# A change to a kernel

A Trainium2 kernel in raw Bass. Each change is traced through the code before it is run; then its result is given, and at the end why.

## The inputs

From the reference program:

~~~python
kernel_name = 'mk_adj_ffn_d1_adj_r2_e6e06a'
~~~

The reference program's inputs, by name, type and shape:

~~~text
x: float32 [128, 64, 128]
adj: float32 [128, 64, 64]
L0_gnn_epsilon: float32 []
L0_gnn_W1: float32 [128, 512]
L0_gnn_b1: float32 [512]
L0_gnn_rms_weight: float32 [512]
L0_gnn_W2: float32 [512, 128]
L0_gnn_b2: float32 [128]
L0_ffn_Wg: float32 [128, 8]
L0_ffn_bg: float32 [8]
L0_ffn_W1: float32 [8, 128, 512]
L0_ffn_b1: float32 [8, 512]
L0_ffn_W2: float32 [8, 512, 128]
L0_ffn_b2: float32 [8, 128]
~~~

## The kernel

This version passes the check below. Parts that the changes do not touch are left out, as marked.

~~~python
from contextlib import ExitStack
import numpy as np
import concourse.bass as bass
from concourse import mybir
F32 = mybir.dt.float32
BF16 = mybir.dt.bfloat16
I32 = mybir.dt.int32
U32 = mybir.dt.uint32
ALU = mybir.AluOpType
ACT = mybir.ActivationFunctionType
AX = mybir.AxisListType
P = 128
JT = 4
GROUP = JT * P
SLOTS = 128
TOP_K = 2
RING = 16
BLOCKS = 4
LN_EPS = 1e-5
RMS_EPS = 1e-6
EARLY_GROUPS = 12
STATS_FROM = 5
TOKEN, WEIGHT, MEAN, RSTD, X2 = 0, 1, 3, 4, 5
WID = X2 + P
class Chain:
    def __init__(self, engine, sem):
        self.engine, self.sem, self.n = engine, sem, 0
    def link(self, instruction):
        self.n += 1
        instruction.then_inc(self.sem, 1)
        self.engine.wait_ge(self.sem, self.n)
def moe_gnn(nc, x, x_t, adj_t, epsilon, g_w1, g_b1, vectors, g_w2, g_b2, f_wg, f_bg, f_w1, f_w2, f_b2, out):
    T, D = out.shape
    H = g_w1.shape[1]
    E = f_wg.shape[1]
    NODES = 64
    C = H // P
    G = T // GROUP
    KE = TOP_K * E
    ZW = P + E
    PAY = X2 + ZW
    REGION = T + SLOTS
    DUMMY = E * REGION
    TILES = (T + E * (SLOTS - 1)) // SLOTS
    NT = TOP_K * TILES
    EARLY = (EARLY_GROUPS * GROUP - E * (SLOTS - 1)) // SLOTS
    BLOCK = 2 * C * P + C + P
    OB1, OB2, OW2 = C * P, C * P + C, C * P + C + P
    NV = vectors.shape[0]
    GRW, GB2, FB1 = 0, C, C + 1
    XT_RING, ADJ_RING = 4, 8
    AHEAD = 4
    assert EARLY >= RING + KE and D == P and C == 4 and G > 8 and SLOTS == P
    with ExitStack() as ctx:
        def sb(name, shape, dt=F32):
            return ctx.enter_context(nc.sbuf_tensor(name, shape, dt))
        def sem(name):
            return ctx.enter_context(nc.semaphore(name))
        rows = [nc.dram_tensor(f"dispatched_rows{k}", (DUMMY + SLOTS, WID), F32).ap() for k in range(TOP_K)]
        ident = sb("ident", [P, P])
        eps_ident = sb("eps_ident", [P, P])
        ones = sb("ones", [P, P])
        minus_ones = sb("minus_ones", [P, P])
        ones_bf = sb("ones_bf", [P, P], BF16)
        before = sb("before", [P, P], BF16)
# ... lines 66 to 71 left out
        eps_col = sb("eps_col", [P, 1])
# ... lines 73 to 75 left out
        w2e = sb("w2e", [P, C, ZW])
# ... lines 77 to 84 left out
        spare = block_w[:].rearrange("p b w -> p (b w)")
# ... lines 86 to 90 left out
        adj_in = sb("adj_in", [P, ADJ_RING, JT, NODES])
        adj_blocks = sb("adj_blocks", [P, 4, JT, P])
# ... lines 93 to 145 left out
        ps = ctx.enter_context(nc.psum_tensor("ps", [P, 8, 512], F32))
        H_BANKS, X2_BANK, AGG_BANK, QR_BANK, SM_BANK = 3, 3, 5, 6, 7
        MS, PR, TO = 0, 64, 192
        LAST_GATE, LAST_RANKS, LAST_FIRSTS = 9, 9, 11
        SECONDS_FROM = 3
        SECONDS_LEFT = 3 * (G + 1 - SECONDS_FROM)
        TURN_BANK, Y_BANK, FH_BANKS = 5, X2_BANK, 3
        x_loaded = [sem(f"x_loaded{g}") for g in range(G)]
        adj_loaded = [sem(f"adj_loaded{g}") for g in range(G)]
        xt_loaded = [sem(f"xt_loaded{g}") for g in range(G)]
        w1_loaded = sem("w1_loaded")
        b1_loaded = sem("b1_loaded")
        eps_loaded = sem("eps_loaded")
        gate_loaded = sem("gate_loaded")
        w2_loaded = sem("w2_loaded")
        experts_loaded = sem("experts_loaded")
        pool_consts = sem("pool_consts")
        setup_pe = sem("setup_pe")
        setup_act = sem("setup_act")
        setup_dve = sem("setup_dve")
        eps_chain = sem("eps_chain")
        ln1_chain = sem("ln1_chain")
        var1_ready = sem("var1_ready")
        rstd_stored = sem("rstd_stored")
        rstd1_ready = sem("rstd1_ready")
        xn_ready = sem("xn_ready")
        adj_ready = sem("adj_ready")
        agg_done = sem("agg_done")
        agg_copied = sem("agg_copied")
        q_done = sem("q_done")
        prod_ready = sem("prod_ready")
        ms_done = sem("ms_done")
        ms_ready = sem("ms_ready")
        rrms_ready = sem("rrms_ready")
        powers_ready = sem("powers_ready")
        spread_done = sem("spread_done")
        agg_r_ready = sem("agg_r_ready")
# ... lines 183 to 213 left out
        y_ready = sem("y_ready")
        added = [sem(f"added{r}") for r in range(RING)]
        def q_bank(g):
            return 1 if g == 1 else QR_BANK
        def live(g):
            return 0 <= g < G
        def after(engine, semaphore, value):
            if value >= 1:
                engine.wait_ge(semaphore, value)
        def cols(g):
            return slice(g * JT, (g + 1) * JT)
        def mean_sq_of(g):
            return powers_in[:, g - 1, 0, :] if g else mean_sq0[:]
        def rrms_of(g, j):
            return powers[:, g - 1, 0, j:j + 1] if g else rrms0[:, j:j + 1]
        def expert_of(engine, i):
            if i < EARLY:
                place = early_expert[i:i + 1, 0:1]
            elif i < TILES:
                place = expert_tab[i - EARLY:i - EARLY + 1, 0:1]
            else:
                place = expert_tab[i - TILES:i - TILES + 1, 1:2]
            return engine.value_load(place, min_val=0, max_val=(E - 1) * BLOCK)
        def row_of(engine, i):
            if i < EARLY:
                place = early_row[i:i + 1, 0:1]
            elif i < TILES:
                place = row_tab[i - EARLY:i - EARLY + 1, 0:1]
            else:
                place = row_tab[i - TILES:i - TILES + 1, 1:2]
            return engine.value_load(place, min_val=0, max_val=DUMMY)
        block = ctx.enter_context(nc.Block())
        @block.sync
        def _(sp):
            def load_x(g):
                sp.dma_start(xs[:, cols(g), :], x[:, cols(g), :]).then_inc(x_loaded[g], 16)
            def load_adj(g):
                sp.dma_start(adj_in[:, g % ADJ_RING, :, :], adj_t[:, cols(g), :]).then_inc(adj_loaded[g], 16)
            def load_xt(g):
                sp.dma_start(xs_t[:, g % XT_RING, :],
                             x_t[:, g * GROUP:(g + 1) * GROUP]).then_inc(xt_loaded[g], 16)
            load_x(0)
            load_adj(0)
            sp.wait_ge(x_loaded[0], 16)
            for g in range(1, G):
                load_x(g)
# ... lines 260 to 263 left out
            for e in range(E):
                blk = experts[:, e * BLOCK:(e + 1) * BLOCK]
                sp.dma_start(blk[:, 0:H], f_w1[e]).then_inc(experts_loaded, 16)
                sp.dma_start(blk[:, OW2:BLOCK].rearrange("p (c d) -> p c d", c=C),
                             f_w2[e].rearrange("(c p) d -> p c d", p=P)).then_inc(experts_loaded, 16)
                sp.dma_start(blk[:, OB2:OB2 + P],
                             f_b2[e:e + 1, :].to_broadcast([P, P])).then_inc(experts_loaded, 16)
            for g in range(XT_RING, G):
                if g + XT_RING < G:
                    sp.wait_ge(adj_ready, g + XT_RING - ADJ_RING + 1)
                    load_adj(g + XT_RING)
                sp.wait_ge(l2_done, g - XT_RING + 1)
                load_xt(g)
            sp.wait_ge(pool_consts, 5)
            for k in range(TOP_K):
                sp.dma_start(rows[k][DUMMY:DUMMY + SLOTS, :], pad_rows[:]).then_inc(padded, 16)
            def pad(g):
                end = sp.value_load(region_end[0:1, g:g + 1], min_val=0, max_val=DUMMY - SLOTS)
                sp.dma_start(rows[g // E][bass.ds(end, SLOTS), :], pad_rows[:]).then_inc(padded, 16)
            def load_slots(i):
                r = i % RING
                if i >= RING:
                    sp.wait_ge(added[r], 16 * (i // RING))
                first = row_of(sp, i)
                sp.dma_start(slot_rows[:, r, :],
                             rows[i // TILES][bass.ds(first, SLOTS), :]).then_inc(slots_loaded[r], 16)
            sp.wait_ge(early_table_ready, 1)
            sp.wait_ge(early_dispatched, 16 * JT * EARLY_GROUPS)
            for i in range(RING):
                if i < 4:
                    sp.wait_ge((h_done, h_done, prefix_done, l2_done)[i],
                               (C * (G - 2) + 1, C * (G - 1), G - 2, G - 1)[i])
                elif i < 6:
                    sp.wait_ge(h_done, (C * (G - 1) + 1, C * G)[i - 4])
                else:
                    sp.wait_ge(slots_normed, i - 5)
                load_slots(i)
            for i in range(RING, EARLY):
                load_slots(i)
                if i == EARLY - KE:
                    sp.wait_ge(ends_ready, 1)
                if i >= EARLY - KE:
                    pad(i - (EARLY - KE))
            sp.wait_ge(tables_ready, 1)
            sp.wait_ge(padded, 16 * (KE + TOP_K))
            sp.wait_ge(late_dispatched, 16 * JT * (G - EARLY_GROUPS))
            for i in range(EARLY, TILES):
                load_slots(i)
            sp.wait_ge(second_dispatched, 16 * JT * G)
            for i in range(TILES, NT):
                load_slots(i)
            for r in range(RING):
                sp.wait_ge(added[r], 16 * len(range(r, NT, RING)))
        @block.gpsimd
        def _(pool):
            pool.memset(ident[:], 0.0).then_inc(pool_consts, 1)
            pool.memset(ones[:], 1.0)
            pool.memset(minus_ones[:], -1.0)
            pool.memset(neg_half[:], -0.5)
            pool.wait_ge(pool_consts, 1)
            pool.affine_select(out=ident[:], in_=ident[:], compare_op=ALU.not_equal, fill=1.0,
                               base=0, pattern=[[-1, P]], channel_multiplier=1).then_inc(pool_consts, 1)
            pool.memset(before[:], 0.0).then_inc(pool_consts, 1)
            pool.memset(ones_bf[:], 1.0)
            pool.memset(pad_rows[:], 0.0)
            pool.iota(expert_no[:], [[1, E]], base=0, channel_multiplier=0,
                      allow_small_or_imprecise_dtypes=True)
            pool.wait_ge(pool_consts, 3)
            pool.affine_select(out=before[:], in_=before[:], compare_op=ALU.is_ge, fill=1.0,
                               base=0, pattern=[[-1, P]], channel_multiplier=1).then_inc(pool_consts, 1)
            def pow_ln1(g):
                pool.wait_ge(var1_ready, g + 1)
                pool.tensor_tensor(rstd1[:, cols(g)], var1[:, cols(g)], neg_half[:, 0:JT],
                                   ALU.pow).then_inc(rstd1_ready, 1)
            def pow_rms0():
                pool.wait_ge(ms_ready, 1)
                pool.tensor_tensor(rrms0[:], mean_sq0[:], neg_half[:, 0:JT], ALU.pow).then_inc(rrms_ready, 1)
            def pow_step(s):
                first = 0 if live(s + 1) else 1
                last = 1 if s == 0 else 3 if live(s + STATS_FROM - 1) else 2
                if first == 0:
                    pool.wait_ge(ms_ready, s + 2)
                if last > 1:
                    pool.wait_ge(var2_ready, s)
                if last > 2:
                    pool.wait_ge(var1_ready, s + STATS_FROM)
                pool.tensor_tensor(powers[:, s, first:last, :], powers_in[:, s, first:last, :],
                                   neg_half[:, 0:(last - first) * JT].rearrange("p (a j) -> p a j", j=JT),
                                   ALU.pow).then_inc(powers_ready, 1)
            def dispatch(g, j, k):
                if k == 1:
                    signal = second_dispatched
                else:
                    signal = early_dispatched if g < EARLY_GROUPS else late_dispatched
                pool.wait_ge(rows_ready, g + 1)
                pool.wait_ge(rstd_stored, g + 1)
                pool.indirect_dma_start(
                    rows[k], bass.IndirectOffsetOnAxis(row_idx[:, g, j * TOP_K + k:j * TOP_K + k + 1], 0),
                    payload[:, g * JT + j, 0:WID], None).then_inc(signal, 16)
            def second(n):
                dispatch(n // JT, n % JT, 1)
            def write_tile(i):
                r = i % RING
                pool.wait_ge(y_ready, i + 1)
                token = bass.IndirectOffsetOnAxis(slot_rows[:, r, TOKEN:TOKEN + 1].bitcast(I32), 0)
                if i < TILES:
                    pool.indirect_dma_start(out, token, y_out[:, r, :], None, bounds_check=T - 1,
                                            oob_is_err=False).then_inc(added[r], 16)
                else:
                    pool.indirect_dma_start(out, token, y_out[:, r, :], None, bounds_check=T - 1,
                                            oob_is_err=False, compute_op=ALU.add).then_inc(added[r], 16)
            pow_ln1(0)
            pow_ln1(1)
            pool.iota(tile_no[:], [[1, 1]], base=0, channel_multiplier=1,
                      allow_small_or_imprecise_dtypes=True)
            pool.memset(pad_rows[:, TOKEN:TOKEN + 1].bitcast(I32), T)
            pool.iota(payload[:, :, TOKEN].bitcast(I32), [[P, G * JT]], base=0,
                      channel_multiplier=1).then_inc(pool_consts, 1)
            pow_rms0()
            pow_ln1(2)
            pow_step(0)
            pow_ln1(3)
            pow_ln1(4)
            for s in range(1, G + 1):
                if s < G:
                    pow_step(s)
                if live(s - 2):
                    dispatch(s - 2, 0, 0)
                    dispatch(s - 2, 1, 0)
# ... lines 393 to 402 left out
            for i in range(NT):
                if LAST_FIRSTS <= i < LAST_FIRSTS + JT:
                    dispatch(G - 1, i - LAST_FIRSTS, 0)
                n = SECONDS_LEFT + (i - 1) // 5 * 2 + (i % 5 == 3)
                if i % 5 in (1, 3) and n < G * JT:
                    second(n)
                if i == TILES:
                    for q in range(RING):
                        pool.wait_ge(added[q], 16 * len(range(q, TILES, RING)))
                write_tile(i)
        @block.tensor
        def _(pe):
            def bank(b, first, width):
                return ps[:, b, first:first + width]
            def setup_quad():
                pe.wait_ge(setup_dve, 1)
                for c in range(C):
                    mm = pe.transpose(bank(1, c * P, P), w1b[:, c * P:(c + 1) * P], ident[:])
                mm.then_inc(setup_pe, 1)
                pe.wait_ge(setup_act, 1)
                for c in range(C):
                    mm = pe.matmul(bank(2, 0, P), w1b_t[:, c, :], w1b_t[:, c, :],
                                   start=(c == 0), stop=(c == C - 1))
                mm.then_inc(setup_pe, 1)
            def setup_turns():
                pe.wait_ge(gate_loaded, 32)
                pe.matmul(bank(4, 0, E), ones[:], wg[:], start=True, stop=True).then_inc(setup_pe, 1)
                pe.transpose(bank(3, 0, NV), vec_rows[:], ident[0:NV, 0:NV]).then_inc(setup_pe, 1)
                pe.wait_ge(w2_loaded, 48)
                for c in range(C):
                    mm = pe.transpose(bank(0, c * P, P), w2e[:, c, 0:P], ident[:])
                mm.then_inc(setup_pe, 1)
            def setup_gate():
                pe.wait_ge(setup_act, 3)
                pe.wait_ge(setup_dve, 5)
                for c in range(C):
                    pe.matmul(bank(4, c * E, E), w2_t[:, c, :], ident_wg[:, P:ZW], start=True, stop=True)
                pe.matmul(bank(4, C * E, E), b2_rows[:], ident_wg[:, P:ZW],
                          start=True, stop=True).then_inc(setup_pe, 1)
            def aggregate(g):
                pe.wait_ge(xn_ready, g + 1)
                pe.wait_ge(adj_ready, g + 1)
                after(pe, agg_copied, g)
                for j in range(JT):
                    mm = pe.matmul(bank(AGG_BANK, j * P, P), xn[:, g % 3, j, :], adj_blocks[:, g % 4, j, :],
                                   start=True, stop=True)
                mm.then_inc(agg_done, 1)
            def quadratic(g):
                pe.wait_ge(agg_copied, g + 1)
                if g > 1:
                    pe.wait_ge(agg_r_ready, g)
                pe.matmul(bank(q_bank(g), 0, GROUP), quad[:], agg[:, g % 3, :],
                          start=True, stop=True).then_inc(q_done, 1)
            def sum_squares(g):
                pe.wait_ge(prod_ready, g + 1)
                after(pe, ms_ready, g)
                after(pe, prefix_used, g - 2)
                for j in range(JT):
                    mm = pe.matmul(bank(SM_BANK, MS + j, 1), prod[:, j * P:(j + 1) * P], ones[:, 0:1],
                                   start=True, stop=True)
                mm.then_inc(ms_done, 1)
            def spread(g):
                if g == 0:
                    pe.wait_ge(rrms_ready, 1)
                else:
                    pe.wait_ge(powers_ready, g)
                for j in range(JT):
                    mm = pe.transpose(bank(QR_BANK, j * P, P), rrms_of(g, j).to_broadcast([P, P]), ident[:])
                mm.then_inc(spread_done, 1)
            def first_layer(s, chunks):
                pe.wait_ge(agg_r_ready, s + 1)
                for c in chunks:
                    n = C * s + c
                    after(pe, hidden_ready, n - H_BANKS + 1)
                    pe.matmul(bank(n % H_BANKS, 0, GROUP), w1b[:, c * P:(c + 1) * P], agg_r[:, s % 2, :],
                              start=True, stop=True).then_inc(h_done, 1)
            def x2_part(j):
                return bank(X2_BANK + j % 2, j // 2 * ZW, ZW)
            def residual(s, j):
                pe.matmul(x2_part(j), xs_t[:, s % XT_RING, j * P:(j + 1) * P], ident_wg[:],
                          start=True, stop=False)
            def second_layer(s, j):
                for c in range(C):
                    if j == 0:
                        pe.wait_ge(hidden_ready, C * s + c + 1)
                    mm = pe.matmul(x2_part(j), hidden[:, c, j * P:(j + 1) * P], w2e[:, c, :],
                                   start=False, stop=(c == C - 1))
                return mm
            def prefix(g):
# ... lines 492 to 494 left out
                W = JT * KE
                pe.matmul(bank(SM_BANK, PR, W), before[:], ch, start=True, stop=False)
                for d in range(1, JT):
                    pe.matmul(ps[:, SM_BANK, PR + d * KE:PR + W], ones_bf[:], ch[:, 0:W - d * KE],
                              start=False, stop=(d == JT - 1))
                for j in range(JT):
                    mm = pe.matmul(bank(SM_BANK, TO, KE), ones_bf[:], ch[:, j * KE:(j + 1) * KE],
                                   start=(j == 0), stop=(j == JT - 1))
                mm.then_inc(prefix_done, 1)
            pe.wait_ge(pool_consts, 2)
            for _ in range(10):
                pe.matmul(bank(QR_BANK, 0, P), ones[:], ones[:], start=True, stop=True)
            pe.wait_ge(b1_loaded, 16)
            pe.matmul(bank(0, 0, H), ones[0:1, :], b1_row, start=True, stop=False)
            pe.wait_ge(w1_loaded, 16)
            pe.matmul(bank(0, 0, H), minus_ones[:], w1g, start=False, stop=True).then_inc(setup_pe, 1)
            setup_quad()
            aggregate(0)
            pe.wait_ge(setup_act, 2)
            quadratic(0)
            pe.wait_ge(pool_consts, 4)
            aggregate(1)
            sum_squares(0)
            setup_turns()
            quadratic(1)
            setup_gate()
            spread(0)
            sum_squares(1)
            for s in range(G):
                first_layer(s, range(C))
                if s == 0:
                    aggregate(2)
                    pe.wait_ge(setup_dve, 8)
                pe.wait_ge(xt_loaded[s], 16)
                after(pe, x2_ready, 2 * s)
                residual(s, 0)
                residual(s, 1)
                second_layer(s, 0)
                if live(s + 1):
                    spread(s + 1)
                second_layer(s, 1)
# ... lines 536 to 547 left out
            def turn(i):
                pe.wait_ge(slots_normed, i + 1)
                after(pe, slots_copied, i - 1)
                pe.transpose(bank(TURN_BANK + i % 2, 0, P), slot_n[:, i % (AHEAD + 1), :], ident[:]).then_inc(slots_turned, 1)
            def layer1(i):
                pe.wait_ge(slots_copied, i + 1)
                pe.wait_ge(block_ready, i + 1)
                for c in range(C):
                    after(pe, gelu_ready, 2 * (2 * i + c // 2 - FH_BANKS + 1))
                    mm = pe.matmul(bank((2 * i + c // 2) % FH_BANKS, c % 2 * SLOTS, SLOTS),
                                   block_w[:, i % BLOCKS, c * P:(c + 1) * P], slot_t[:, i % 2, :],
                                   start=True, stop=True)
                    if c % 2:
                        mm.then_inc(fh_done, 1)
            def layer2(i):
                if i == EARLY:
# ... lines 564 to 569 left out
                for c in range(C):
                    mm = pe.matmul(bank(Y_BANK + i % 2, 0, P), gelu_t[:, i % 2, c, :],
                                   experts[:, bass.ds(at + (OW2 + c * P), P)],
                                   start=(c == 0), stop=(c == C - 1))
                mm.then_inc(y_done, 1)
            pe.wait_ge(early_table_ready, 1)
            turn(0)
# ... lines 577 to 587 left out
        def _(act):
            act.dma_start(w1g, g_w1).then_inc(w1_loaded, 16)
            act.dma_start(b1_row, g_b1).then_inc(b1_loaded, 16)
            act.dma_start(eps_col[:], epsilon.to_broadcast([P, 1])).then_inc(eps_loaded, 16)
            act.wait_ge(pool_consts, 2)
            act.activation(table_warm[:], ones[:, 0:1], ACT.Silu)
            act.wait_ge(w1_loaded, 16)
            act.dma_start(wg[:], f_wg).then_inc(gate_loaded, 16)
            act.dma_start(vec_rows[:], vectors).then_inc(gate_loaded, 16)
            act.dma_start(w2e[:, :, 0:P], g_w2.rearrange("(c p) d -> p c d", p=P)).then_inc(w2_loaded, 16)
            act.dma_start(b2_all[:, 0:P], g_b2.to_broadcast([P, P])).then_inc(w2_loaded, 16)
            act.dma_start(bg_all[:], f_bg.to_broadcast([P, E])).then_inc(w2_loaded, 16)
            def turn_w1():
                act.wait_ge(setup_pe, 2)
                act.copy(spare[:, 3 * H:4 * H], ps[:, 1, :]).then_inc(setup_act, 1)
                act.wait_ge(setup_pe, 3)
                act.activation(quad[:], ps[:, 2, 0:P], ACT.Copy, scale=1.0 / H).then_inc(setup_act, 1)
            def turn_w2():
                act.wait_ge(setup_pe, 6)
                act.copy(spare[:, 4 * H:5 * H], ps[:, 0, :]).then_inc(setup_act, 1)
            def silu(s, c):
                act.wait_ge(h_done, C * s + c + 1)
                if c == 0:
                    after(act, l2_done, s)
                act.activation(hidden[:, c, :], ps[:, (C * s + c) % H_BANKS, :], ACT.Silu,
                               scale=vec_cols[:, GRW + c:GRW + c + 1]).then_inc(hidden_ready, 1)
            def tanh(g):
                act.wait_ge(gap_ready, g + 1)
                act.wait_ge(powers_ready, g + 2)
                act.copy(payload[:, cols(g), RSTD], powers[:, g + 1, 1, :]).then_inc(rstd_stored, 1)
                act.activation(half_tanh[:, cols(g)], gap[:, cols(g)], ACT.Tanh, scale=0.5).then_inc(tanh_ready, 1)
            def copy_agg(g):
                act.wait_ge(agg_done, g + 1)
                after(act, agg_r_ready, g - 2)
                act.activation(agg[:, g % 3, :], ps[:, AGG_BANK, :], ACT.Identity,
                               bias=ones[:, 0:1]).then_inc(agg_copied, 1)
            turn_w1()
            copy_agg(0)
            copy_agg(1)
            turn_w2()
            act.wait_ge(setup_dve, 4)
            for s in range(G):
                for c in range(C):
                    silu(s, c)
                    if s == 0 and c == C - 1:
                        copy_agg(2)
                if live(s - 1):
                    tanh(s - 1)
                if live(s + 3):
                    copy_agg(s + 3)
            def copy_slots(i):
                act.wait_ge(slots_turned, i + 1)
                after(act, fh_done, 2 * (i - 1))
                act.copy(slot_t[:, i % 2, :], ps[:, TURN_BANK + i % 2, 0:SLOTS]).then_inc(slots_copied, 1)
            def gelu(i):
                after(act, y_done, i - 1)
                for c in range(C):
                    act.wait_ge(fh_done, 2 * i + c // 2 + 1)
                    act.activation(gelu_t[:, i % 2, c, :],
                                   ps[:, (2 * i + c // 2) % FH_BANKS, c % 2 * SLOTS:(c % 2 + 1) * SLOTS], ACT.Gelu,
                                   bias=block_w[:, i % BLOCKS, OB1 + c:OB1 + c + 1]).then_inc(gelu_ready, 1)
# ... lines 649 to 656 left out
        def _(dve):
# ... lines 658 to 661 left out
            setup = Chain(dve, setup_dve)
            def stats1_of(g):
                dve.wait_ge(x_loaded[g], 16)
                for j in range(JT):
                    m = dve.bn_stats(stats1[:, j, :], xs[:, g * JT + j, :])
                ln1.link(m)
                for j in range(JT):
                    m = dve.bn_aggr(mv1[:, g * JT + j, :], stats1[:, j, :])
                ln1.link(m)
                var = var1[:, cols(g)] if g < STATS_FROM else powers_in[:, g - STATS_FROM + 1, 2, :]
                dve.tensor_scalar(var, mv1[:, cols(g), 1], LN_EPS, None, ALU.add).then_inc(var1_ready, 1)
            def norm1(g):
                if g < STATS_FROM:
                    dve.wait_ge(rstd1_ready, g + 1)
                else:
                    dve.wait_ge(powers_ready, g - STATS_FROM + 2)
                after(dve, agg_done, g - 2)
                for j in range(JT):
                    t = g * JT + j
                    rstd = rstd1[:, t:t + 1] if g < STATS_FROM else powers[:, g - STATS_FROM + 1, 2, j:j + 1]
                    m = dve.tensor_scalar(xn[:, g % 3, j, :], xs[:, t, :], mv1[:, t, 0:1], rstd,
                                          ALU.subtract, ALU.mult)
                m.then_inc(xn_ready, 1)
            def place_adj(g):
                dve.wait_ge(adj_loaded[g], 16)
                after(dve, agg_done, g - 3)
                for h in range(P // NODES):
                    half = slice(h * NODES, (h + 1) * NODES)
                    m = dve.tensor_tensor(
                        adj_blocks[half, g % 4, :, half], adj_in[half, g % ADJ_RING, :, :],
                        eps_ident[half, half].rearrange("p (a n) -> p a n", a=1).to_broadcast([NODES, JT, NODES]),
                        ALU.add)
                m.then_inc(adj_ready, 1)
            def product(g):
                dve.wait_ge(q_done, g + 1)
                after(dve, ms_done, g)
                dve.tensor_tensor(prod[:], agg[:, g % 3, :], ps[:, q_bank(g), :], ALU.mult).then_inc(prod_ready, 1)
            def mean_square(g):
                dve.wait_ge(ms_done, g + 1)
                dve.tensor_scalar(mean_sq_of(g), ps[:, SM_BANK, MS:MS + JT], RMS_EPS, RMS_EPS,
                                  ALU.add, ALU.max).then_inc(ms_ready, 1)
            def scale_agg(g):
                dve.wait_ge(spread_done, g + 1)
                after(dve, h_done, C * (g - 1))
                dve.tensor_tensor(agg_r[:, g % 2, :], agg[:, g % 3, :], ps[:, QR_BANK, :],
                                  ALU.mult).then_inc(agg_r_ready, 1)
            def take_x2(g):
                dve.wait_ge(l2_done, g + 1)
                for h in range(2):
                    m = dve.tensor_tensor(
                        payload[:, g * JT + h:(g + 1) * JT:2, X2:PAY],
                        ps[:, X2_BANK + h, 0:2 * ZW].rearrange("p (j w) -> p j w", j=2),
                        b2_all[:].rearrange("p (a w) -> p a w", a=1).to_broadcast([P, 2, ZW]), ALU.add)
                    m.then_inc(x2_ready, 1)
            def stats2_of(g):
                dve.wait_ge(x2_ready, 2 * (g + 1))
                for j in range(JT):
                    m = dve.bn_stats(stats2[:, j, :], payload[:, g * JT + j, X2:X2 + P])
                ln2.link(m)
            def moments2_of(g):
                mine = payload[:, cols(g), :]
                for j in range(JT):
                    m = dve.bn_aggr(payload[:, g * JT + j, MEAN:RSTD + 1], stats2[:, j, :])
                ln2.link(m)
                dve.tensor_scalar(powers_in[:, g + 1, 1, :], mine[:, :, RSTD], LN_EPS, None,
                                  ALU.add).then_inc(var2_ready, 1)
            def gate_scores(g):
                dve.wait_ge(powers_ready, g + 2)
                rstd2 = powers[:, g + 1, 1, :].rearrange("p (j a) -> p j a", a=1)
                gate.link(dve.tensor_tensor(scaled[:], payload[:, cols(g), X2 + P:PAY],
                                            rstd2.to_broadcast([P, JT, E]), ALU.mult))
                gate.link(dve.tensor_tensor(logits[:], scaled[:],
                                            bg_all[:].rearrange("p (a e) -> p a e", a=1).to_broadcast([P, JT, E]),
                                            ALU.add))
            def gate_top(g):
                for j in range(JT):
                    m = dve.max(top_vals[:, j, :], logits[:, j, :])
                gate.link(m)
            def gate_index(g):
                for j in range(JT):
                    m = dve.max_index(top_idx[:, j, :], top_vals[:, j, :], logits[:, j, :])
                gate.link(m)
            def gate_choice(g):
                dve.tensor_tensor(gap[:, cols(g)], top_vals[:, :, 0], top_vals[:, :, 1],
                                  ALU.subtract).then_inc(gap_ready, 1)
                gate.link(dve.tensor_copy(top_no[:], top_idx[:, :, 0:TOP_K]))
                after(dve, prefix_done, g - 1)
                for k in range(TOP_K):
                    m = dve.tensor_tensor(
                        chosen[:, g % 2, :].rearrange("p (j k e) -> p j k e", j=JT, k=TOP_K)[:, :, k, :],
                        top_no[:, :, k:k + 1].to_broadcast([P, JT, E]),
                        expert_no[:].rearrange("p (a e) -> p a e", a=1).to_broadcast([P, JT, E]),
                        ALU.is_equal)
                m.then_inc(chosen_ready, 1)
            def rank_rows(g):
                dve.wait_ge(prefix_done, g + 1)
                ranks.link(dve.tensor_tensor(
                    row_cand[:], ps[:, SM_BANK, PR:PR + JT * KE].rearrange("p (j g) -> p j g", j=JT),
                    next_row[:].rearrange("p (a g) -> p a g", a=1).to_broadcast([P, JT, KE]), ALU.add))
                dve.tensor_tensor(next_row[:], next_row[:], ps[:, SM_BANK, TO:TO + KE],
                                  ALU.add).then_inc(prefix_used, 1)
                ranks.link(dve.tensor_tensor(
                    row_cand[:], row_cand[:], chosen[:, g % 2, :].rearrange("p (j g) -> p j g", j=JT), ALU.mult))
            def place_rows(g):
                ranks.link(dve.tensor_reduce(
                    row_f[:], row_cand[:].rearrange("p j (k e) -> p (j k) e", k=TOP_K), AX.X, ALU.add))
                dve.wait_ge(tanh_ready, g + 1)
                for k in range(TOP_K):
                    dve.tensor_scalar(payload[:, cols(g), WEIGHT + k], half_tanh[:, cols(g)], 0.5 - k, 0.5,
                                      ALU.mult, ALU.add)
                dve.tensor_copy(row_idx[:, g, :], row_f[:]).then_inc(rows_ready, 1)
            def setup_eps():
                dve.wait_ge(eps_loaded, 16)
                dve.wait_ge(pool_consts, 2)
                eps.link(dve.tensor_scalar(eps_ident[:], ident[:], eps_col[:, 0:1], None, ALU.mult))
            def setup_w1():
                dve.wait_ge(setup_pe, 1)
                setup.link(dve.scalar_tensor_tensor(w1b[:], ps[:, 0, :], 1.0 / D, w1g, ALU.mult, ALU.add))
            def setup_wg():
                dve.wait_ge(gate_loaded, 32)
                dve.wait_ge(setup_pe, 4)
                setup.link(dve.scalar_tensor_tensor(ident_wg[:, P:ZW], ps[:, 4, 0:E], -1.0 / D, wg[:],
                                                    ALU.mult, ALU.add))
                setup.link(dve.tensor_copy(ident_wg[:, 0:P], ident[:]))
                dve.wait_ge(setup_pe, 5)
                setup.link(dve.tensor_copy(vec_cols[:], ps[:, 3, 0:NV]))
                setup.link(dve.tensor_copy(b2_rows[:], vec_cols[:, GB2:GB2 + 1].to_broadcast([P, P])))
            def setup_rows():
                for k in range(TOP_K):
                    dve.tensor_scalar(region_base[:, k * E:(k + 1) * E], expert_no[:], float(REGION),
                                      None, ALU.mult)
                    m = dve.tensor_scalar(next_row[:, k * E:(k + 1) * E], expert_no[:], float(REGION),
                                          None, ALU.mult)
                setup.link(m)
            def setup_w2():
                dve.wait_ge(w2_loaded, 48)
                dve.wait_ge(setup_pe, 7)
                setup.link(dve.tensor_copy(w2e[:, :, P:ZW], ps[:, 4, 0:C * E].rearrange("p (c e) -> p c e", c=C)))
                setup.link(dve.tensor_copy(b2_all[:, P:ZW], ps[:, 4, C * E:(C + 1) * E]))
            tables = Chain(dve, table_chain)
            def early_table_1():
                full, cum = tiles_f[:, 0:E], tiles_cum[:, 0:E]
                dve.wait_ge(pool_consts, 5)
                dve.memset(zeros_e[:], 0.0)
                tables.link(dve.tensor_tensor(count_i[:, 0:E], next_row[:, 0:E], region_base[:, 0:E], ALU.subtract))
# ... lines 807 to 834 left out
            def ends():
                tables.link(dve.tensor_copy(region_end[:], next_row[:]))
                dve.tensor_tensor(tiles_f[:], next_row[:], region_base[:], ALU.subtract).then_inc(ends_ready, 1)
            def last_tables_1():
                dve.wait_ge(ends_ready, 1)
                tables.link(dve.tensor_scalar(count_i[:], tiles_f[:], float(SLOTS - 1), None, ALU.add))
                tables.link(dve.tensor_scalar(tiles_i[:], count_i[:], SLOTS.bit_length() - 1, None,
                                              ALU.logical_shift_right))
                tables.link(dve.tensor_copy(tiles_f[:], tiles_i[:]))
                tables.link(dve.tensor_tensor(tiles_f[:, 0:E], tiles_f[:, 0:E], taken[:], ALU.subtract))
            def last_tables_2():
                dve.tensor_scalar(skip[:], tiles_f[:], -float(SLOTS), float(REGION), ALU.mult, ALU.add)
                for k in range(TOP_K):
                    ks = slice(k * E, (k + 1) * E)
                    m = dve.tensor_tensor_scan(tiles_cum[:, ks], tiles_f[:, ks], zeros_e[:], 0.0, ALU.add, ALU.add)
                tables.link(m)
            def last_tables_3():
                dve.scalar_tensor_tensor(skip[:, 0:E], taken_step[:], float(SLOTS), skip[:, 0:E], ALU.mult, ALU.add)
                tables.link(dve.tensor_scalar(passed[:], tiles_cum[:], tile_no[:, 0:1], None, ALU.is_le))
                dve.tensor_reduce(tile_expert[:], passed[:].rearrange("p (k e) -> p k e", k=TOP_K), AX.X, ALU.add)
            def last_tables_4():
                tables.link(dve.tensor_tensor(skipped[:], passed[:], skip[:], ALU.mult))
                tables.link(dve.tensor_reduce(tile_row[:], skipped[:].rearrange("p (k e) -> p k e", k=TOP_K),
                                              AX.X, ALU.add))
                dve.tensor_scalar(over[:], tile_expert[:], float(E), float(DUMMY), ALU.is_ge, ALU.mult)
            def last_tables_5():
                tables.link(dve.tensor_tensor(tile_row[:], tile_row[:], first_row[:], ALU.add))
                tables.link(dve.tensor_tensor(tile_row[:], tile_row[:], over[:], ALU.add))
                tables.link(dve.tensor_scalar(expert_tab[:], tile_expert[:], float(E - 1), float(BLOCK),
                                              ALU.min, ALU.mult))
                dve.tensor_scalar(row_tab[:], tile_row[:], float(DUMMY), None, ALU.min).then_inc(tables_ready, 1)
            def copy_block(i, at):
                after(dve, y_done, i - BLOCKS + 1)
                dve.tensor_copy(block_w[:, i % BLOCKS, :], experts[:, bass.ds(at, OW2)]).then_inc(block_ready, 1)
            def norm_slots(i):
                dve.wait_ge(slots_loaded[i % RING], 16 * (i // RING + 1))
                after(dve, slots_turned, i - AHEAD)
                row = slot_rows[:, i % RING, :]
                dve.tensor_scalar(slot_n[:, i % (AHEAD + 1), :], row[:, X2:WID], row[:, MEAN:MEAN + 1], row[:, RSTD:RSTD + 1],
                                  ALU.subtract, ALU.mult).then_inc(slots_normed, 1)
            eps = Chain(dve, eps_chain)
            eps.link(dve.memset(adj_blocks[:], 0.0))
            stats1_of(0)
            setup_eps()
            setup_w1()
            place_adj(0)
            norm1(0)
            stats1_of(1)
            place_adj(1)
            norm1(1)
            product(0)
            stats1_of(2)
            mean_square(0)
            setup_wg()
            product(1)
            setup_rows()
            scale_agg(0)
            mean_square(1)
            norm1(2)
            place_adj(2)
            setup_w2()
            stats1_of(3)
            place_adj(3)
            stats1_of(4)
            for s in range(G):
                if live(s - 1):
                    take_x2(s - 1)
                    stats2_of(s - 1)
                    moments2_of(s - 1)
                if s > 0 and live(s + 1):
                    mean_square(s + 1)
                if s == 0:
                    scale_agg(1)
                if live(s + 3):
                    norm1(s + 3)
                if live(s + 4):
                    place_adj(s + 4)
                if live(s + STATS_FROM):
                    stats1_of(s + STATS_FROM)
                if s == EARLY_GROUPS + 1:
                    early_table_1()
                if live(s - 1):
                    gate_scores(s - 1)
                    gate_top(s - 1)
                if s > 0 and live(s + 1):
                    scale_agg(s + 1)
                if live(s - 1):
                    gate_index(s - 1)
                    gate_choice(s - 1)
                if s == EARLY_GROUPS + 1:
                    early_table_2()
                if live(s + 2):
                    product(s + 2)
                if s == G - 1:
                    copy_block(0, expert_of(dve, 0))
# ... lines 930 to 936 left out
            def finish(i):
                r, k = i % RING, i // TILES
                dve.wait_ge(y_done, i + 1)
                dve.tensor_tensor(y_bias[:, i % 2, :], ps[:, Y_BANK + i % 2, 0:P],
                                  block_w[:, i % BLOCKS, OB2:OB2 + P], ALU.add).then_inc(y_chain, 1)
                dve.wait_ge(y_chain, i + 1)
                after(dve, added[r], 16 * (i // RING))
# ... lines 944 to 991 left out
_IN = ["x", "x_t", "adj_t", "epsilon", "g_w1", "g_b1", "vectors", "g_w2", "g_b2", "f_wg", "f_bg", "f_w1", "f_w2",
       "f_b2"]
def kernel(x, adj, L0_gnn_epsilon, L0_gnn_W1, L0_gnn_b1, L0_gnn_rms_weight, L0_gnn_W2, L0_gnn_b2,
# ... lines 995 to 997 left out
    B, N, D = x.shape
    E = L0_ffn_Wg.shape[1]
# ... lines 1000 to 1018 left out
    for name in _IN:
        a = np.ascontiguousarray(given[name])
        arrays[f"in_{name}"] = a
        args.append(nc.dram_tensor(f"in_{name}", a.shape, mybir.dt.from_np(a.dtype), kind="ExternalInput").ap())
    out = nc.dram_tensor("out_y", (B * N, D), F32, kind="ExternalOutput").ap()
# ... lines 1024 to 1027 left out
~~~

## The check

Each version is built for the chip and then run in the instruction-level simulator with its race detector on. The run must end, and the outputs must be finite and agree with the reference within bounds. A version can fail by a data race, a semaphore race, a deadlock, NaN or inf, wrong values, a read of memory that it has not written, or a refusal by the build. The simulator fills memory that was never written with NaN and refuses most reads of bytes that still belong to an earlier tile.

## Change 1, to the kernel above

~~~diff
--- before.py
+++ after.py
@@ -48,7 +48,7 @@
     OB1, OB2, OW2 = C * P, C * P + C, C * P + C + P
     NV = vectors.shape[0]
     GRW, GB2, FB1 = 0, C, C + 1
-    XT_RING, ADJ_RING = 4, 8
+    XT_RING, ADJ_RING, PLACED = 4, 8, 4
     AHEAD = 4
     assert EARLY >= RING + KE and D == P and C == 4 and G > 8 and SLOTS == P
     with ExitStack() as ctx:
@@ -163,12 +163,15 @@
         setup_pe = sem("setup_pe")
         setup_act = sem("setup_act")
         setup_dve = sem("setup_dve")
-        eps_chain = sem("eps_chain")
+        eps_ready = sem("eps_ready")
         ln1_chain = sem("ln1_chain")
         var1_ready = sem("var1_ready")
         rstd_stored = sem("rstd_stored")
         rstd1_ready = sem("rstd1_ready")
         xn_ready = sem("xn_ready")
+        adj_clear = sem("adj_clear")
+        adj_half = sem("adj_half")
+        adj_placed = sem("adj_placed")
         adj_ready = sem("adj_ready")
         agg_done = sem("agg_done")
         agg_copied = sem("agg_copied")
@@ -217,6 +220,17 @@
             return 1 if g == 1 else QR_BANK
         def live(g):
             return 0 <= g < G
+        def wait_adj(engine, g):
+            if g < PLACED:
+                engine.wait_ge(adj_placed, g + 1)
+            else:
+                engine.wait_ge(adj_ready, g - PLACED + 1)
+        def half_of_adj(engine, g, h):
+            half = slice(h * NODES, (h + 1) * NODES)
+            return engine.tensor_tensor(
+                adj_blocks[half, g % 4, :, half], adj_in[half, g % ADJ_RING, :, :],
+                eps_ident[half, half].rearrange("p (a n) -> p a n", a=1).to_broadcast([NODES, JT, NODES]),
+                ALU.add)
         def after(engine, semaphore, value):
             if value >= 1:
                 engine.wait_ge(semaphore, value)
@@ -270,7 +284,7 @@
                              f_b2[e:e + 1, :].to_broadcast([P, P])).then_inc(experts_loaded, 16)
             for g in range(XT_RING, G):
                 if g + XT_RING < G:
-                    sp.wait_ge(adj_ready, g + XT_RING - ADJ_RING + 1)
+                    wait_adj(sp, g + XT_RING - ADJ_RING)
                     load_adj(g + XT_RING)
                 sp.wait_ge(l2_done, g - XT_RING + 1)
                 load_xt(g)
@@ -335,6 +349,12 @@
                 pool.wait_ge(var1_ready, g + 1)
                 pool.tensor_tensor(rstd1[:, cols(g)], var1[:, cols(g)], neg_half[:, 0:JT],
                                    ALU.pow).then_inc(rstd1_ready, 1)
+            def place_adj(g):
+                pool.wait_ge(adj_loaded[g], 16)
+                half_of_adj(pool, g, 0).then_inc(adj_half, 1)
+                pool.wait_ge(adj_half, g + 1)
+                half_of_adj(pool, g, 1).then_inc(adj_placed, 1)
+                pool.wait_ge(adj_placed, g + 1)
             def pow_rms0():
                 pool.wait_ge(ms_ready, 1)
                 pool.tensor_tensor(rrms0[:], mean_sq0[:], neg_half[:, 0:JT], ALU.pow).then_inc(rrms_ready, 1)
@@ -373,6 +393,11 @@
                     pool.indirect_dma_start(out, token, y_out[:, r, :], None, bounds_check=T - 1,
                                             oob_is_err=False, compute_op=ALU.add).then_inc(added[r], 16)
             pow_ln1(0)
+            pool.wait_ge(adj_clear, 1)
+            pool.wait_ge(eps_ready, 1)
+            pool.wait_ge(rstd1_ready, 1)
+            place_adj(0)
+            place_adj(1)
             pow_ln1(1)
             pool.iota(tile_no[:], [[1, 1]], base=0, channel_multiplier=1,
                       allow_small_or_imprecise_dtypes=True)
@@ -380,8 +405,14 @@
             pool.iota(payload[:, :, TOKEN].bitcast(I32), [[P, G * JT]], base=0,
                       channel_multiplier=1).then_inc(pool_consts, 1)
             pow_rms0()
+            pool.wait_ge(pool_consts, 5)
+            pool.wait_ge(rrms_ready, 1)
+            place_adj(2)
+            pow_step(0)
             pow_ln1(2)
-            pow_step(0)
+            pool.wait_ge(powers_ready, 1)
+            pool.wait_ge(rstd1_ready, 3)
+            place_adj(3)
             pow_ln1(3)
             pow_ln1(4)
             for s in range(1, G + 1):
@@ -414,11 +445,15 @@
         def _(pe):
             def bank(b, first, width):
                 return ps[:, b, first:first + width]
-            def setup_quad():
+            def busy(count):
+                for _ in range(count):
+                    pe.matmul(bank(QR_BANK, 0, P), ones[:], ones[:], start=True, stop=True)
+            def setup_w1_t():
                 pe.wait_ge(setup_dve, 1)
                 for c in range(C):
                     mm = pe.transpose(bank(1, c * P, P), w1b[:, c * P:(c + 1) * P], ident[:])
                 mm.then_inc(setup_pe, 1)
+            def setup_quad():
                 pe.wait_ge(setup_act, 1)
                 for c in range(C):
                     mm = pe.matmul(bank(2, 0, P), w1b_t[:, c, :], w1b_t[:, c, :],
@@ -428,9 +463,11 @@
                 pe.wait_ge(gate_loaded, 32)
                 pe.matmul(bank(4, 0, E), ones[:], wg[:], start=True, stop=True).then_inc(setup_pe, 1)
                 pe.transpose(bank(3, 0, NV), vec_rows[:], ident[0:NV, 0:NV]).then_inc(setup_pe, 1)
+            def setup_w2_t():
                 pe.wait_ge(w2_loaded, 48)
+                pe.wait_ge(setup_dve, 4)
                 for c in range(C):
-                    mm = pe.transpose(bank(0, c * P, P), w2e[:, c, 0:P], ident[:])
+                    mm = pe.transpose(bank(3, c * P, P), w2e[:, c, 0:P], ident[:])
                 mm.then_inc(setup_pe, 1)
             def setup_gate():
                 pe.wait_ge(setup_act, 3)
@@ -441,7 +478,7 @@
                           start=True, stop=True).then_inc(setup_pe, 1)
             def aggregate(g):
                 pe.wait_ge(xn_ready, g + 1)
-                pe.wait_ge(adj_ready, g + 1)
+                wait_adj(pe, g)
                 after(pe, agg_copied, g)
                 for j in range(JT):
                     mm = pe.matmul(bank(AGG_BANK, j * P, P), xn[:, g % 3, j, :], adj_blocks[:, g % 4, j, :],
@@ -502,27 +539,32 @@
                                    start=(j == 0), stop=(j == JT - 1))
                 mm.then_inc(prefix_done, 1)
             pe.wait_ge(pool_consts, 2)
-            for _ in range(10):
-                pe.matmul(bank(QR_BANK, 0, P), ones[:], ones[:], start=True, stop=True)
             pe.wait_ge(b1_loaded, 16)
             pe.matmul(bank(0, 0, H), ones[0:1, :], b1_row, start=True, stop=False)
             pe.wait_ge(w1_loaded, 16)
             pe.matmul(bank(0, 0, H), minus_ones[:], w1g, start=False, stop=True).then_inc(setup_pe, 1)
+            busy(2)
+            aggregate(0)
+            setup_w1_t()
+            busy(3)
             setup_quad()
-            aggregate(0)
+            setup_turns()
             pe.wait_ge(setup_act, 2)
             quadratic(0)
             pe.wait_ge(pool_consts, 4)
             aggregate(1)
             sum_squares(0)
-            setup_turns()
             quadratic(1)
-            setup_gate()
+            setup_w2_t()
             spread(0)
             sum_squares(1)
             for s in range(G):
-                first_layer(s, range(C))
-                if s == 0:
+                if s > 0:
+                    first_layer(s, range(C))
+                else:
+                    first_layer(0, (0, 1))
+                    setup_gate()
+                    first_layer(0, (2, 3))
                     aggregate(2)
                     pe.wait_ge(setup_dve, 8)
                 pe.wait_ge(xt_loaded[s], 16)
@@ -594,6 +636,8 @@
             act.wait_ge(w1_loaded, 16)
             act.dma_start(wg[:], f_wg).then_inc(gate_loaded, 16)
             act.dma_start(vec_rows[:], vectors).then_inc(gate_loaded, 16)
+            act.wait_ge(eps_loaded, 16)
+            act.activation(eps_ident[:], ident[:], ACT.Identity, scale=eps_col[:, 0:1]).then_inc(eps_ready, 1)
             act.dma_start(w2e[:, :, 0:P], g_w2.rearrange("(c p) d -> p c d", p=P)).then_inc(w2_loaded, 16)
             act.dma_start(b2_all[:, 0:P], g_b2.to_broadcast([P, P])).then_inc(w2_loaded, 16)
             act.dma_start(bg_all[:], f_bg.to_broadcast([P, E])).then_inc(w2_loaded, 16)
@@ -604,7 +648,7 @@
                 act.activation(quad[:], ps[:, 2, 0:P], ACT.Copy, scale=1.0 / H).then_inc(setup_act, 1)
             def turn_w2():
                 act.wait_ge(setup_pe, 6)
-                act.copy(spare[:, 4 * H:5 * H], ps[:, 0, :]).then_inc(setup_act, 1)
+                act.copy(spare[:, 4 * H:5 * H], ps[:, 3, :]).then_inc(setup_act, 1)
             def silu(s, c):
                 act.wait_ge(h_done, C * s + c + 1)
                 if c == 0:
@@ -621,8 +665,8 @@
                 after(act, agg_r_ready, g - 2)
                 act.activation(agg[:, g % 3, :], ps[:, AGG_BANK, :], ACT.Identity,
                                bias=ones[:, 0:1]).then_inc(agg_copied, 1)
+            copy_agg(0)
             turn_w1()
-            copy_agg(0)
             copy_agg(1)
             turn_w2()
             act.wait_ge(setup_dve, 4)
@@ -686,11 +730,7 @@
                 dve.wait_ge(adj_loaded[g], 16)
                 after(dve, agg_done, g - 3)
                 for h in range(P // NODES):
-                    half = slice(h * NODES, (h + 1) * NODES)
-                    m = dve.tensor_tensor(
-                        adj_blocks[half, g % 4, :, half], adj_in[half, g % ADJ_RING, :, :],
-                        eps_ident[half, half].rearrange("p (a n) -> p a n", a=1).to_broadcast([NODES, JT, NODES]),
-                        ALU.add)
+                    m = half_of_adj(dve, g, h)
                 m.then_inc(adj_ready, 1)
             def product(g):
                 dve.wait_ge(q_done, g + 1)
@@ -770,10 +810,6 @@
                     dve.tensor_scalar(payload[:, cols(g), WEIGHT + k], half_tanh[:, cols(g)], 0.5 - k, 0.5,
                                       ALU.mult, ALU.add)
                 dve.tensor_copy(row_idx[:, g, :], row_f[:]).then_inc(rows_ready, 1)
-            def setup_eps():
-                dve.wait_ge(eps_loaded, 16)
-                dve.wait_ge(pool_consts, 2)
-                eps.link(dve.tensor_scalar(eps_ident[:], ident[:], eps_col[:, 0:1], None, ALU.mult))
             def setup_w1():
                 dve.wait_ge(setup_pe, 1)
                 setup.link(dve.scalar_tensor_tensor(w1b[:], ps[:, 0, :], 1.0 / D, w1g, ALU.mult, ALU.add))
@@ -872,39 +908,38 @@
                 row = slot_rows[:, i % RING, :]
                 dve.tensor_scalar(slot_n[:, i % (AHEAD + 1), :], row[:, X2:WID], row[:, MEAN:MEAN + 1], row[:, RSTD:RSTD + 1],
                                   ALU.subtract, ALU.mult).then_inc(slots_normed, 1)
-            eps = Chain(dve, eps_chain)
-            eps.link(dve.memset(adj_blocks[:], 0.0))
+            dve.memset(adj_blocks[:], 0.0).then_inc(adj_clear, 1)
             stats1_of(0)
-            setup_eps()
+            norm1(0)
             setup_w1()
-            place_adj(0)
-            norm1(0)
             stats1_of(1)
-            place_adj(1)
             norm1(1)
             product(0)
-            stats1_of(2)
+            setup_wg()
             mean_square(0)
-            setup_wg()
+            setup_rows()
             product(1)
-            setup_rows()
             scale_agg(0)
             mean_square(1)
+            stats1_of(2)
+            stats1_of(3)
             norm1(2)
-            place_adj(2)
             setup_w2()
-            stats1_of(3)
-            place_adj(3)
+            norm1(3)
+            scale_agg(1)
             stats1_of(4)
-            for s in range(G):
+            dve.wait_ge(adj_clear, 1)
+            dve.wait_ge(eps_ready, 1)
+            place_adj(4)
+            product(2)
+            stats1_of(5)
+            for s in range(1, G):
                 if live(s - 1):
                     take_x2(s - 1)
                     stats2_of(s - 1)
                     moments2_of(s - 1)
-                if s > 0 and live(s + 1):
+                if live(s + 1):
                     mean_square(s + 1)
-                if s == 0:
-                    scale_agg(1)
                 if live(s + 3):
                     norm1(s + 3)
                 if live(s + 4):
@@ -916,7 +951,7 @@
                 if live(s - 1):
                     gate_scores(s - 1)
                     gate_top(s - 1)
-                if s > 0 and live(s + 1):
+                if live(s + 1):
                     scale_agg(s + 1)
                 if live(s - 1):
                     gate_index(s - 1)
~~~

### Trace

1. Hunks in order.
- `PLACED = 4`: groups 0..3 of `adj_blocks` are placed by GpSimd.
- `eps_chain` becomes `eps_ready`; new `adj_clear`, `adj_half`, `adj_placed`.
- `wait_adj` picks `adj_placed` (g<4) or `adj_ready`; `half_of_adj` holds the old add.
- SP: ring wait before `load_adj` uses `wait_adj`.
- Pool: `place_adj(0..3)` added; `pow_step(0)` moves before `pow_ln1(2)`.
- PE: `busy` (bank 6), `setup_w1_t` (bank 1), `setup_w2_t` (bank 3, was 0), `setup_gate` (bank 4) moves between chunks 1 and 2 of `first_layer(0)`; new order.
- ACT: writes `eps_ident`; `turn_w2` reads bank 3; `copy_agg(0)` precedes `turn_w1`.
- DVE: `setup_eps` removed, prologue reordered, trip s=0 peeled.

2. Adjacency counts. Pool raises `adj_placed` to 1..4 for g=0..3. DVE `place_adj(4)` gives `adj_ready`=1, loop s=1 places g=5 giving 2, so `adj_ready` = g−3 = `g - PLACED + 1`. SP at g=4 waits `wait_adj(sp, 0)`, `adj_placed`≥1, then loads adj 8 into slot 0; at g=8 it waits `adj_ready`≥1 and loads adj 12 into slot 4, read by `place_adj(4)`. Half 0 of a pool placement is finished through `adj_half` before half 1 increments. Counts match.

3. First writers. `adj_blocks` is cleared by the DVE memset; pool waits `adj_clear`≥1. `eps_ident` is written by ACT after `pool_consts`≥2 (ident) and `eps_loaded`≥16; pool and DVE both wait `eps_ready`≥1, replacing the waits of `setup_eps`. Pool operands are all SBUF with equal partition halves. DVE `place_adj(4)` overwrites slot 0 after `agg_done`≥1, which closes the reuse. The early loads of adj 1..7 lie in left-out lines 260 to 263.

4. Setup semaphore numbering. `setup_pe`: bias 1, `setup_w1_t` 2, `setup_quad` 3, `setup_turns` 4 and 5, `setup_w2_t` 6, `setup_gate` 7: the old numbers. `setup_dve`: w1 1, wg 2..5, rows 6, w2 7 and 8. `setup_act`: 1, 2, 3. Every existing threshold keeps its meaning.

5. Deadlock in the start. DVE `stats1_of(0)` → pool `pow_ln1(0)` → `norm1(0)`, `xn_ready`=1. `eps_ready` needs only `w1_loaded`, `eps_loaded`. Pool places 0, 1. PE bias matmul gives `setup_pe`=1, `aggregate(0)`, ACT `copy_agg(0)`, DVE `setup_w1`, PE `setup_w1_t`, `turn_w1`, `setup_quad`, `setup_turns`, `quadratic(0)`. `aggregate(1)` needs `norm1(1)`, which needs `pow_ln1(1)`, reachable after `stats1_of(1)`. `product(0)`, `setup_wg` (`setup_pe` 4, 5 done), `sum_squares(0)`, `mean_square(0)`, `pow_rms0`. `quadratic(1)`, `setup_w2_t`, `spread(0)`, `product(1)`, `sum_squares(1)`, `scale_agg(0)`, `mean_square(1)` gives `ms_ready`=2, so `pow_step(0)` (first=0, last=1) runs. `stats1_of(2)` gives `var1_ready`=3, `pow_ln1(2)`, `norm1(2)`. All of these are met in sequence.

6. Deadlock in trip 0. `first_layer(0,(0,1))` needs `agg_r_ready`≥1. `setup_gate` needs `setup_act`≥3 (`turn_w2` after `setup_pe`≥6) and `setup_dve`≥5; it gives 7 and `setup_w2` gives `setup_dve`=8. `aggregate(2)` needs `xn_ready`≥3, `adj_placed`≥3, `agg_copied`≥2. `norm1(3)` needs `rstd1_ready`≥4: pool `place_adj(3)`, then `pow_ln1(3)` with `var1_ready`≥4 from `stats1_of(3)`. `scale_agg(1)` needs `spread(1)`, which needs `powers_ready`≥1. `product(2)` needs `q_done`≥3 from left-out lines 536 to 547; the DVE work before it is the old prologue's and the old s=0 trip's, and the moved `stats1_of(5)` is first needed by `pow_step(1)` (`var1_ready`≥6), which feeds `spread(2)` at PE trip 1. Increments of `var1_ready` stay in order 0..5. No cycle appears in the printed lines.

7. Bank 3. `setup_turns` writes `vec_rows` turned; DVE reads it in link 4; `setup_w2_t` waits `setup_dve`≥4. ACT `turn_w2` reads after `setup_pe`≥6. The next write, `residual(0,0)`, follows `setup_gate`'s `setup_act`≥3. That bank is ordered throughout.

8. Bank 4. DVE reads `ps[:,4,0:E]` in link 2; `setup_gate` waits ≥5. `setup_w2` reads after `setup_pe`≥7; `residual(0,1)` follows `setup_dve`≥8. Chunks 2 and 3 of `first_layer(0)` use banks 2 and 0, away from bank 4.

9. Banks 0, 1, 2. Bank 0: DVE read in link 1, PE has waited `setup_dve`≥1 before chunk 0; chunk 3 waits `hidden_ready`≥1. Bank 1: `setup_w1_t` write, ACT read (`setup_act`≥1 seen by PE), `quadratic(1)` write, DVE `product(1)` read, then chunk 1. Is that read done before chunk 1 writes? `sum_squares(1)` waits `prod_ready`≥2 before the loop, and that increment sits on the reading instruction. Bank 2: ACT read gives `setup_act`=2, waited before `quadratic(0)`.

10. Banks 5, 6, 7. `aggregate(1)` waits `agg_copied`≥1. `busy` writes bank 6 with `ones` (written before the `pool_consts` increments PE waits on); `quadratic(0)` writes it later, and the Trainium skill's "TensorE: Matmul & The Clock Gate" states matmuls start and end in program order. `busy(2)` comes after the bias group's `stop=True`, in another bank. `product(0)` reads bank 6; `spread(0)` follows `sum_squares(0)`, which waited `prod_ready`≥1. Bank 7: `mean_square(0)` read, `sum_squares(1)` waits `ms_ready`≥1.

11. DVE same-engine hazards; the Trainium skill's "VectorE: DVE Perf Modes" warns a read-after-write needs a semaphore. `norm1(0)` reads `mv1` after `ln1.link`. `stats1_of(2)` then `stats1_of(3)` share `stats1`; the second `ln1.link` of group 2 completes the `bn_aggr` reads first. `prod`: `product(1)` waits `ms_done`≥1, `product(2)` ≥2. `xn` slot 0: `norm1(3)` waits `agg_done`≥1. `setup_wg` reads `ident`; DVE knows it through `rstd1_ready`, raised by pool after its wait on `pool_consts`≥3. `setup_rows` reads `expert_no`, whose iota carries no increment; later pool instructions complete (`rstd1_ready`) before DVE passes `norm1(0)`, and the Trainium skill's "GPSIMD Engine Reference" has each core finish its share of one instruction before the next, with completion needing all eight.

12. Pool neighbours. Each placement half runs after a wait on the previous pool instruction (`rstd1_ready`≥1, `adj_half`, `adj_placed`, `pool_consts`≥5 with `rrms_ready`≥1, `powers_ready`≥1 with `rstd1_ready`≥3). `pow_step(0)` reads `powers_in[:,0,0]`, written by `mean_square(1)`, under `ms_ready`≥2. Neighbouring pows touch disjoint columns.

13. ACT. `silu(0,c)` reads `vec_cols` after `setup_dve`≥4. `copy_agg(2)` reuses no live slot; `copy_agg(3)` waits `agg_r_ready`≥1, raised after `product(0)` on DVE. `spare[4H:5H]` is read by `setup_gate` after `setup_act`≥3. Values: Identity with `scale=eps_col` and no bias gives eps·ident, the same matrix; the pool add is fp32.

14. Weighing. No certain fault was found: counts renumber consistently, no cycle shows, each PSUM reuse has a wait. The riskiest new access is the `setup_w2_t` write to bank 3 over the vector columns DVE reads, closed by `pe.wait_ge(setup_dve, 4)`. Residual risk lies in left-out PE and SP lines and in the build accepting the pool's broadcast operand. The forecast is a pass.

Verdict before the run: it passes the check (chance of passing: 77 in 100).

### Result

The version passed the check.

## Why change 1 passed

A near version failed with a data race:

~~~text
RaceCondition: Serialization hazard (Pool instruction with Q7 core 4 reading SBUF partitions 64-79 then Pool instruction with Q7 core 0 reading SBUF partitions 64-79): the earlier instruction is Pool instruction #16 and engine Pool is only synchronized with Pool instructions through #11 when the current instruction issues; two Q7 cores both reading, or both writing, the same 16 SBUF partitions at the same time can corrupt data and hang the Pool engine (seen on trn2 hardware). Make the Pool engine wait for the earlier instruction's completion before it issues the current one.
Earlier instruction:
[cut]
~~~

From that version to this one:

~~~diff
--- before.py
+++ after.py
@@ -171,4 +171,5 @@
         xn_ready = sem("xn_ready")
         adj_clear = sem("adj_clear")
+        adj_half = sem("adj_half")
         adj_placed = sem("adj_placed")
         adj_ready = sem("adj_ready")
@@ -351,7 +352,8 @@
             def place_adj(g):
                 pool.wait_ge(adj_loaded[g], 16)
-                for h in range(P // NODES):
-                    m = half_of_adj(pool, g, h)
-                m.then_inc(adj_placed, 1)
+                half_of_adj(pool, g, 0).then_inc(adj_half, 1)
+                pool.wait_ge(adj_half, g + 1)
+                half_of_adj(pool, g, 1).then_inc(adj_placed, 1)
+                pool.wait_ge(adj_placed, g + 1)
             def pow_rms0():
                 pool.wait_ge(ms_ready, 1)
@@ -394,4 +396,5 @@
             pool.wait_ge(adj_clear, 1)
             pool.wait_ge(eps_ready, 1)
+            pool.wait_ge(rstd1_ready, 1)
             place_adj(0)
             place_adj(1)
@@ -403,7 +406,11 @@
                       channel_multiplier=1).then_inc(pool_consts, 1)
             pow_rms0()
+            pool.wait_ge(pool_consts, 5)
+            pool.wait_ge(rrms_ready, 1)
             place_adj(2)
             pow_step(0)
             pow_ln1(2)
+            pool.wait_ge(powers_ready, 1)
+            pool.wait_ge(rstd1_ready, 3)
             place_adj(3)
             pow_ln1(3)
~~~

The exposed place is `half_of_adj(pool, g, 1)`, newly run on GpSimd. Its operands start at partition 64, and cores count from the operand's start, so core 0 serves partitions 64-79. A 128-partition Pool instruction gives those partitions to core 4.

The rule comes from the message: two Q7 cores reading, or writing, the same 16 partitions need a completion wait, whatever the tensors. Consecutive Pool instructions are no barrier between cores.

The pair is likely `pow_ln1(0)`, then half 1 of `place_adj(0)`. `pow_ln1(0)` is the 11th printed Pool instruction. The `before` memset, covered by `pool.wait_ge(pool_consts, 3)`, is the 6th. That gap of five matches #16 and #11.

In the near version, `adj_clear`, `eps_ready` and `adj_loaded` do not cover that pow. `pool.wait_ge(rstd1_ready, 1)` now does.

The trailing `pool.wait_ge(adj_placed, g + 1)` keeps half 1 apart from the next 128-partition instruction. The waits before `place_adj(2)` and `place_adj(3)` repeat the guard; no run that removes one of them alone is shown. In the original kernel this add ran only on DVE, which has no Q7 cores.

On a chip. No chip run of this version is shown, and a pass in the simulator leaves that open.

The trace in hindsight. Step 12 decided it by listing the wait before each placement half, but it never named the shift of cores at partition 64. Step 14 ranked bank 3 as riskiest, while the near failure lies in Pool.

False steps:
- Step 5, "`eps_ready` needs only `w1_loaded`, `eps_loaded`": ACT first waits `pool_consts`≥2.
- Step 12, "Neighbouring pows touch disjoint columns": `pow_step(0)` and `pow_ln1(2)` both read `neg_half` columns 0:4. They are safe because both only read those columns, neither writes bytes the other touches, and both start at partition 0, so each core keeps its partitions.

Steps 3 and 6 rested on left-out lines (early adj loads, `q_done`≥3). The pass settles, in the simulator, that no cycle forms and that the build accepts the Pool broadcast operand.

To carry over. When an op on a partition slice that does not start at 0 moves to GpSimd, map its cores from the operand's start partition. Check for a completion wait before and after it against neighbouring Pool instructions that cover the same partitions, reads against reads included.
